# A change to a kernel

A Trainium2 kernel in Tile for eight cores. Each change is traced through the code before it is run; then its result is given, and at the end why.

## The inputs

From the reference program:

~~~python
kernel_name = 'mk_cond_seq_d2_seqx_r4_335717'
~~~

The reference program's inputs, by name, type and shape, before any split over the cores:

~~~text
x: bfloat16 [4, 512, 256]
cond_2048: bfloat16 [4, 512]
mask_BxSx1_fk1: bfloat16 [4, 512, 1]
mask_BxS_ff1: bfloat16 [4, 512]
L0_cond_ln_w: bfloat16 [256]
L0_cond_ln_b: bfloat16 [256]
L0_cond_Wq: bfloat16 [256, 256]
L0_cond_bq: bfloat16 [256]
L0_cond_Wk: bfloat16 [256, 256]
L0_cond_bk: bfloat16 [256]
L0_cond_Wv: bfloat16 [256, 256]
L0_cond_bv: bfloat16 [256]
L0_cond_W_emb: bfloat16 [512, 512]
L0_cond_b_emb: bfloat16 [512]
L0_cond_ln2_w: bfloat16 [256]
L0_cond_ln2_b: bfloat16 [256]
L0_cond_W_out: bfloat16 [256, 256]
L0_cond_b_out: bfloat16 [256]
L1_cond_norm_w: bfloat16 [256]
L1_cond_norm_b: bfloat16 [256]
L1_cond_q_w: bfloat16 [256, 256]
L1_cond_q_b: bfloat16 [256]
L1_cond_k_w: bfloat16 [256, 256]
L1_cond_k_b: bfloat16 [256]
L1_cond_v_w: bfloat16 [256, 256]
L1_cond_v_b: bfloat16 [256]
L1_cond_emb_w: bfloat16 [512, 512]
L1_cond_emb_b: bfloat16 [512]
L1_cond_sb_norm_w: bfloat16 [256]
L1_cond_sb_norm_b: bfloat16 [256]
L1_cond_out_w: bfloat16 [256, 256]
L1_cond_out_b: bfloat16 [256]
~~~

## The kernel

This version passes the check below.

~~~python
import concourse.bass as bass
from concourse import mybir
from concourse.libnrt import CoreAddress, get_dma_mask_from_physical
from concourse.replica_groups import logical_to_physical_core_id
BF = mybir.dt.bfloat16
F32 = mybir.dt.float32
ACTF = mybir.ActivationFunctionType
ALU = mybir.AluOpType
AX = mybir.AxisListType
PAIR = ("core_a", "core_b")
SHIFT = 40.0
RLO, RHI = 1e-30, 1e20
def input_shard_spec():
    return {
        "x": (PAIR, "hbm", None),
        "cond_2048": (PAIR, None),
        "mask_BxSx1_fk1": (PAIR, "hbm", None),
        "mask_BxS_ff1": (PAIR, "hbm"),
    }
def _phys(arm, rank):
    return logical_to_physical_core_id(arm.logical - arm.logical % 8 + rank, arm.node_id_4)
def _route(arm, rank):
    dst = _phys(arm, rank)
    a = CoreAddress.from_physical(dst)
    mask = get_dma_mask_from_physical(_phys(arm, arm.logical % 8), dst)
    return dict(pid=a.pnc, routing_id=a.rid, dma_engine_mask=mask)
def _to_rank0_total(arm):
    dst = _phys(arm, 0)
    return sum(bin(get_dma_mask_from_physical(_phys(arm, r), dst)).count("1") for r in range(8))
def kernel(tc, ins, outs):
    with tc.sbuf_pool(name="sb", bufs=1) as sb, tc.psum_pool(name="ps", bufs=1) as psp:
        _body(tc, ins, outs[0], sb, psp)
def _body(tc, ins, out, sb, psp):
    nc = tc.nc
    V, S, G, T = nc.vector, nc.scalar, nc.gpsimd, nc.tensor
    ET = mybir.EngineType
    count = [0]
    def sbt(shape, dt, name):
        return sb.tile(shape, dt, name=name, tag=name)
    def ps(bank, shape, dt=F32):
        count[0] += 1
        n = f"p{count[0]}"
        return psp.tile(shape, dt, name=n, tag=n, offset=bank * 2048)
    eb = sbt([128, 2, 4], F32, "eb")
    ap_ = sbt([128, 2, 128], BF, "ap")
    kp = sbt([128, 2, 2, 256], BF, "kp")
    ve = sbt([128, 4, 16, 17], BF, "ve")
    all0 = sbt([128, 8, 256], BF, "all0")
    all1 = sbt([128, 8, 256], BF, "all1")
    def col(name, n=2):
        t = sbt([128, n], BF, "c_" + name)
        nc.sync.dma_start(out=t[:], in_=ins[name].rearrange("(c p) -> p c", p=128))
        return t
    def row(name, n=256):
        t = sbt([128, n], BF, "r_" + name)
        nc.sync.dma_start(out=t[:], in_=ins[name].rearrange("(o n) -> o n", o=1).broadcast_to([128, n]))
        return t
    def wt(name, k=2, n=256):
        t = sbt([128, k, n], BF, "w_" + name)
        nc.sync.dma_start(out=t[:], in_=ins[name].rearrange("(c p) n -> p c n", p=128))
        return t
    x = sbt([128, 2, 256], BF, "x")
    nc.sync.dma_start(out=x[:], in_=ins["x"][0].rearrange("(t p) d -> p t d", p=128))
    lnw0 = col("L0_cond_ln_w")
    lnb0 = col("L0_cond_ln_b")
    cnd = sbt([128, 4], BF, "cnd")
    nc.sync.dma_start(out=cnd[:], in_=ins["cond_2048"][0].rearrange("(c p) -> p c", p=128))
    m0 = ins["mask_BxSx1_fk1"][0].rearrange("t o -> (t o)")
    mkb = sbt([128, 256], BF, "mkb")
    nc.sync.dma_start(out=mkb[:], in_=m0.rearrange("(o n) -> o n", o=1).broadcast_to([128, 256]))
    wk0 = wt("L0_cond_Wk")
    wq0 = wt("L0_cond_Wq")
    bq0 = row("L0_cond_bq")
    wv0 = wt("L0_cond_Wv")
    bv0 = row("L0_cond_bv")
    mkc0 = sbt([128, 2], BF, "mkc0")
    nc.sync.dma_start(out=mkc0[:], in_=m0.rearrange("(t p) -> p t", p=128))
    wemb0 = wt("L0_cond_W_emb", 4, 512)
    bemb0 = col("L0_cond_b_emb", 4)
    bout0 = row("L0_cond_b_out")
    ln2w0 = col("L0_cond_ln2_w")
    ln2b0 = col("L0_cond_ln2_b")
    wout0 = wt("L0_cond_W_out")
    lnw1 = col("L1_cond_norm_w")
    lnb1 = col("L1_cond_norm_b")
    wk1 = wt("L1_cond_k_w")
    wq1 = wt("L1_cond_q_w")
    qb1 = col("L1_cond_q_b")
    wv1 = wt("L1_cond_v_w")
    bv1 = row("L1_cond_v_b")
    mkc1 = sbt([128, 2], BF, "mkc1")
    nc.sync.dma_start(out=mkc1[:], in_=ins["mask_BxS_ff1"][0].rearrange("(t p) -> p t", p=128))
    wemb1 = wt("L1_cond_emb_w", 4, 512)
    bemb1 = row("L1_cond_emb_b", 512)
    ln2w1 = row("L1_cond_sb_norm_w")
    ln2b1 = row("L1_cond_sb_norm_b")
    bout1 = row("L1_cond_out_b")
    wout1 = wt("L1_cond_out_w")
    ident = sbt([128, 128], BF, "ident")
    G.memset(ident[:], 0.0)
    G.affine_select(out=ident[:], in_=ident[:], compare_op=ALU.not_equal, fill=1.0, base=0,
                    pattern=[[-1, 128]], channel_multiplier=1)
    zero = sbt([128, 512], BF, "zero")
    V.memset(zero[:], 0.0)
    ones = sbt([128, 128], BF, "ones")
    V.memset(ones[:], 1.0)
    mhalf = sbt([128, 1], F32, "mhalf")
    V.memset(mhalf[:], -0.5)
    bdm = sbt([128, 128], F32, "bdm")
    V.memset(bdm[:], 0.0)
    ind = sbt([128, 4], BF, "ind")
    V.memset(ind[:], 0.0)
    for j in range(4):
        V.memset(bdm[32 * j:32 * j + 32, 32 * j:32 * j + 32], 1.0)
        V.memset(ind[32 * j:32 * j + 32, j:j + 1], 1.0)
    par = sbt([128, 2], F32, "par")
    for i in range(2):
        V.tensor_reduce(par[:, i:i + 1], ident[:].rearrange("p (a b c) -> p a b c", a=4, b=2)[:, :, i, :],
                        AX.XY, ALU.add)
    cc_cm = tc.collective(replica_groups=[list(range(8))],
                          shared_outs=[eb[:, 1, :], ap_[:], kp[:, 1], ve[:, 2:4], all0[:], all1[:]], sems=6)
    cc = cc_cm.__enter__()
    def exchange(dst, src, sem):
        for arm in tc.SwitchCoreId([ET.Pool], n=128):
            cc.remote_dma(dst, src, remote_sem=cc.sems[sem], **_route(arm, (arm.logical % 8) ^ 1))
        cc.wait_inc(cc.sems[sem], 16, acquire=[dst])
    def warm(bank, k, n=512):
        d = ps(bank, [128, 512])
        for _ in range(k):
            T.matmul(d[:, 0:n], zero[:, 0:128], zero[:, 0:n], start=True, stop=True)
    def tof(eng, c, n, name):
        t = sbt([128, n], F32, name)
        if eng is S:
            S.copy(t[:], c)
        else:
            eng.tensor_copy(t[:], c)
        return t
    class Stats:
        def __init__(self, src, name, pr=slice(0, 128)):
            self.src, self.pr = src, pr
            self.st = sbt([128, 6], F32, name + "st")
            self.mv = sbt([128, 2], F32, name + "mv")
            self.rs = sbt([128, 1], F32, name + "rs")
        def bn(self):
            V.bn_stats(self.st[self.pr], self.src)
            return self
        def aggr(self):
            V.bn_aggr(self.mv[self.pr], self.st[self.pr])
            return self
        def rstd(self):
            V.tensor_scalar(self.mv[self.pr, 1:2], self.mv[self.pr, 1:2], 1e-5, None, ALU.add)
            G.tensor_tensor(self.rs[self.pr], self.mv[self.pr, 1:2], mhalf[self.pr], ALU.pow)
            return self
        def __getitem__(self, i):
            return (self.mv, self.rs)[i][self.pr]
    def stats(src, name):
        return Stats(src, name).bn().aggr().rstd()
    def norm(dst, src, ms):
        V.tensor_scalar(dst, src, ms[0][:, 0:1], ms[1], ALU.subtract, ALU.mult)
    with tc.manual_schedule(engines={ET.PE, ET.Activation, ET.DVE, ET.Pool}):
        warm(7, 9)
        lw0 = tof(S, lnw0[:], 2, "lw0")
        lb0 = tof(S, lnb0[:], 2, "lb0")
        cth = sbt([128, 4], F32, "cth")
        sc = sbt([128, 4], BF, "sc")
        scb = sbt([128, 4, 128], BF, "scb")
        S.activation(cth[:], cnd[:], ACTF.Tanh, scale=0.5)
        mbb = sbt([128, 256], F32, "mbb")
        S.activation(mbb[:], mkb[:], ACTF.Copy, bias=-1e6, scale=1e6)
        def ln_T(srcs, w, b, dst, nm, filler):
            h = sbt([128, 2, 256], BF, nm + "h")
            ms = [stats(srcs[t], f"{nm}{t}") for t in range(2)]
            p = [[ps(2 * t + d, [128, 128], BF) for d in range(2)] for t in range(2)]
            for t in range(2):
                norm(h[:, t, :], srcs[t], ms[t])
                for d in range(2):
                    T.transpose(p[t][d][:], h[:, t, d * 128:(d + 1) * 128], ident[:])
                filler(t)
            for t in range(2):
                tk = slice(t * 128, (t + 1) * 128)
                V.tensor_scalar(dst[:, 0, tk], p[t][0][:], w[:, 0:1], b[:, 0:1], ALU.mult, ALU.add)
                S.activation(dst[:, 1, tk], p[t][1][:], ACTF.Identity, bias=b[:, 1:2], scale=w[:, 1:2])
        x0 = sbt([128, 2, 256], BF, "x0")
        ln_T([x[:, 0, :], x[:, 1, :]], lw0, lb0, x0, "l0", lambda t: warm(7, 1))
        def proj_tok(p, w, xs, t, brow):
            T.matmul(p, ident[:], brow[:], start=True, stop=False)
            for d in range(2):
                T.matmul(p, xs[:, d, t * 128:(t + 1) * 128], w[:, d, :], start=False, stop=d == 1)
        G.tensor_scalar(cth[:], cth[:], 1.0, 0.5, ALU.add, ALU.mult)
        G.tensor_tensor(sc[:], cth[:], cnd[:], ALU.mult)
        mk0 = tof(G, mkc0[:], 2, "mk0")
        G.tensor_copy(scb[:], sc[:].unsqueeze(2).broadcast_to([128, 4, 128]))
        pkT = [ps(4 + c, [128, 256]) for c in range(2)]
        for t in range(2):
            for c in range(2):
                for d in range(2):
                    T.matmul(pkT[c][:, t * 128:(t + 1) * 128], wk0[:, d, c * 128:(c + 1) * 128],
                             x0[:, d, t * 128:(t + 1) * 128], start=d == 0, stop=d == 1)
        pq = [ps(6 + t, [128, 256]) for t in range(2)]
        pv = [ps(t, [128, 256]) for t in range(2)]
        for t in range(2):
            proj_tok(pq[t][:], wq0, x0, t, bq0)
        for t in range(2):
            proj_tok(pv[t][:], wv0, x0, t, bv0)
        kT = sbt([128, 2, 256], F32, "kT")
        kmx = sbt([128, 2], F32, "kmx")
        ekT = sbt([128, 2, 256], BF, "ekT")
        for c in range(2):
            V.tensor_tensor_reduce(kT[:, c, :], pkT[c][:], mbb[:], 1.0, -3e38, ALU.add, ALU.max, kmx[:, c:c + 1])
            V.tensor_scalar(eb[:, 0, c:c + 1], kmx[:, c:c + 1], -1.0, None, ALU.mult)
            S.activation(ekT[:, c, :], kT[:, c, :], ACTF.Exp, bias=eb[:, 0, c:c + 1], scale=1.0,
                         accum_out=eb[:, 0, 2 + c:3 + c])
        exchange(eb[:, 1, :], eb[:, 0, :], 0)
        qmx = sbt([128, 2, 8], F32, "qmx")
        qs = sbt([128, 2, 8, 32], F32, "qs")
        qe = sbt([128, 2, 256], BF, "qe")
        def qsub(t):
            pqt = pq[t][:].rearrange("p (h d) -> p h d", d=32)
            V.tensor_reduce(qmx[:, t, :], pqt, AX.X, ALU.max)
            V.tensor_tensor(qs[:, t], pqt, qmx[:, t, :].unsqueeze(2).broadcast_to([128, 8, 32]), ALU.subtract)
        pke = [ps(2 + c, [128, 2, 128], BF) for c in range(2)]
        ke = sbt([128, 2, 2, 128], BF, "ke")
        vv = sbt([128, 2, 256], BF, "vv")
        for c in range(2):
            for t in range(2):
                T.transpose(pke[c][:, t, :], ekT[:, c, t * 128:(t + 1) * 128], ident[:])
        qsub(0)
        S.activation(vv[:, 0, :], pv[0][:], ACTF.Copy, scale=mk0[:, 0:1])
        V.tensor_copy(ke[:, 0], pke[0][:])
        S.copy(ke[:, 1], pke[1][:])
        S.activation(vv[:, 1, :], pv[1][:], ACTF.Copy, scale=mk0[:, 1:2])
        qsub(1)
        pc0 = ps(5, [128, 4])
        pa = ps(4, [128, 2, 128])
        for g in range(2):
            for t in range(2):
                T.matmul(pa[:, g, :], ke[:, g, t, :], vv[:, t, g * 128:(g + 1) * 128], start=t == 0, stop=t == 1)
        for t in range(2):
            S.activation(qe[:, t, :], qs[:, t].rearrange("p h d -> p (h d)"), ACTF.Exp)
        ff = sbt([128, 2, 2], F32, "ff")
        tot = sbt([128, 2], F32, "tot")
        fs = sbt([128, 2, 2], F32, "fs")
        V.tensor_tensor(tot[:], eb[:, 0, 0:2], eb[:, 1, 0:2], ALU.min)
        V.tensor_tensor(ff[:], tot[:].unsqueeze(1).broadcast_to([128, 2, 2]), eb[:, :, 0:2], ALU.subtract)
        S.activation(ff[:], ff[:], ACTF.Exp)
        ao = sbt([128, 2, 128], BF, "ao")
        V.tensor_tensor(ao[:], pa[:], bdm[:].unsqueeze(1).broadcast_to([128, 2, 128]), ALU.mult)
        exchange(ap_[:], ao[:], 1)
        for j in range(4):
            for k in range(4):
                T.matmul(pc0[:, j:j + 1], wemb0[:, k, j * 128:(j + 1) * 128], sc[:, k:k + 1], start=k == 0, stop=k == 3)
        pqe = [ps(6 + g, [128, 256], BF) for g in range(2)]
        qeT = sbt([128, 2, 256], BF, "qeT")
        for g in range(2):
            for t in range(2):
                T.transpose(pqe[g][:, t * 128:(t + 1) * 128], qe[:, t, g * 128:(g + 1) * 128], ident[:])
        V.tensor_tensor(fs[:], ff[:], eb[:, :, 2:4], ALU.mult)
        V.tensor_tensor(tot[:], fs[:, 0, :], fs[:, 1, :], ALU.add)
        V.reciprocal(tot[:], tot[:])
        V.tensor_copy(qeT[:, 0, :], pqe[0][:])
        S.copy(qeT[:, 1, :], pqe[1][:])
        V.tensor_tensor(fs[:], ff[:], tot[:].unsqueeze(1).broadcast_to([128, 2, 2]), ALU.mult)
        pqs = ps(2, [128, 2, 2, 4])
        rq = sbt([128, 2, 2, 4], F32, "rq")
        for t in range(2):
            for g in range(2):
                T.matmul(pqs[:, t, g, :], qeT[:, g, t * 128:(t + 1) * 128], ind[:], start=True, stop=True)
        qT = sbt([128, 2, 2, 256], BF, "qT")
        for g in range(2):
            V.tensor_scalar(qT[:, 0, g, :], qeT[:, g, :], fs[:, 0, g:g + 1], None, ALU.mult)
        for g in range(2):
            V.tensor_scalar(qT[:, 1, g, :], qeT[:, g, :], fs[:, 1, g:g + 1], None, ALU.mult)
        V.reciprocal(rq[:], pqs[:])
        def cond_mm(wemb, bemb, bank):
            p = ps(bank, [128, 512])
            T.matmul(p[:], ident[:], bemb[:], start=True, stop=False)
            for k in range(4):
                T.matmul(p[:], scb[:, k, :], wemb[:, k, :], start=False, stop=k == 3)
            return p
        def cond_ab(p, w2, b2, nm):
            e = sbt([128, 512], F32, nm + "e")
            A = sbt([128, 256], F32, nm + "A")
            B = sbt([128, 256], F32, nm + "B")
            S.activation(e[:, 0:256], p[:, 0:256], ACTF.Copy, bias=1.0)
            S.copy(e[:, 256:512], p[:, 256:512])
            G.tensor_tensor(A[:], e[:, 0:256], w2[:], ALU.mult)
            G.tensor_tensor(B[:], e[:, 0:256], b2[:], ALU.mult)
            G.tensor_tensor(B[:], B[:], e[:, 256:512], ALU.add)
            return A, B
        xb = sbt([128, 2, 256], F32, "xb")
        for t in range(2):
            G.tensor_tensor(xb[:, t, :], x[:, t, :], bout0[:], ALU.add)
        e0 = sbt([128, 4], F32, "e0")
        A0 = sbt([128, 2], F32, "A0")
        B0 = sbt([128, 2], F32, "B0")
        V.tensor_tensor(e0[:], pc0[:], bemb0[:], ALU.add)
        G.tensor_scalar(A0[:], e0[:, 0:2], 1.0, None, ALU.add)
        G.tensor_tensor(B0[:], A0[:], ln2b0[:], ALU.mult)
        G.tensor_tensor(A0[:], A0[:], ln2w0[:], ALU.mult)
        G.tensor_tensor(B0[:], B0[:], e0[:, 2:4], ALU.add)
        py = [ps(t, [128, 2, 128]) for t in range(2)]
        for t in range(2):
            T.matmul(py[t][:].rearrange("p g l -> p (g l)"), zero[:, 0:128], zero[:, 0:256], start=True, stop=False,
                     skip_group_check=True)
        for t in range(2):
            for g in range(2):
                T.matmul(py[t][:, g, :], qT[:, 0, g, t * 128:(t + 1) * 128], ao[:, g, :], start=False, stop=False,
                         skip_group_check=True)
        for t in range(2):
            for g in range(2):
                T.matmul(py[t][:, g, :], qT[:, 1, g, t * 128:(t + 1) * 128], ap_[:, g, :], start=False, stop=True,
                         skip_group_check=True)
        class StyleU:
            def __init__(self, y, AB, nm, pr=slice(0, 128)):
                self.y, self.AB, self.pr = y, AB, pr
                self.ms = Stats(y, nm, pr)
                self.za = sbt([128, 256], F32, nm + "za")
                self.u = sbt([128, 256], BF, nm + "u")
            def center(self):
                V.scalar_tensor_tensor(self.za[self.pr], self.y, self.ms[0][:, 0:1], self.AB[0][self.pr],
                                       ALU.subtract, ALU.mult)
                return self
            def finish(self):
                V.scalar_tensor_tensor(self.u[self.pr], self.za[self.pr], self.ms[1], self.AB[1][self.pr],
                                       ALU.mult, ALU.add)
                return self.u
        def style_u(y, AB, nm):
            su = StyleU(y, AB, nm)
            su.ms.bn().aggr().rstd()
            return su.center()
        def style_tr(u, banks):
            pp = [ps(b, [128, 2, 128], BF) for b in banks]
            for p in pp:
                for d in range(2):
                    T.transpose(p[:, d, :], u[:, d * 128:(d + 1) * 128], ident[:])
            return pp
        def style_th(pp, nm):
            th = sbt([128, 2, 128], F32, nm + "t")
            S.activation(th[:], pp[0][:], ACTF.Tanh, scale=0.5)
            return th
        def style_out(pp, th, wout, bank, nm):
            hT = sbt([128, 2, 128], BF, nm + "hT")
            V.scalar_tensor_tensor(hT[:], th[:], 1.0, pp[1][:], ALU.add, ALU.mult)
            po = ps(bank, [128, 256])
            for d in range(2):
                T.matmul(po[:], hT[:, d, :], wout[:, d, :], start=d == 0, stop=d == 1)
            return po
        def residual(dst, po, base):
            V.scalar_tensor_tensor(dst, po[:], 0.5, base, ALU.mult, ALU.add)
        x1 = sbt([128, 2, 256], F32, "x1")
        yn = sbt([128, 2, 256], F32, "yn")
        def y_norm(t):
            V.tensor_tensor(yn[:, t, :].rearrange("p (h l) -> p h l", h=8),
                            py[t][:].rearrange("p g (h l) -> p (g h) l", h=4),
                            rq[:, t].rearrange("p g h -> p (g h)").unsqueeze(2).broadcast_to([128, 8, 32]), ALU.mult)
        zn = sbt([128, 2, 256], BF, "zn")
        h0 = sbt([128, 2, 2, 128], BF, "h0")
        po0 = [ps(4 + 3 * t, [128, 256]) for t in range(2)]
        def z_tail(t, ms):
            norm(zn[:, t, :], yn[:, t, :], ms)
            pz = [ps(b, [128, 128], BF) for b in ((2, 3), (5, 6))[t]]
            for d in range(2):
                T.transpose(pz[d][:], zn[:, t, d * 128:(d + 1) * 128], ident[:])
            for d in range(2):
                S.activation(h0[:, t, d, :], pz[d][:], ACTF.Silu, bias=B0[:, d:d + 1], scale=A0[:, d:d + 1])
            for d in range(2):
                T.matmul(po0[t][:], h0[:, t, d, :], wout0[:, d, :], start=d == 0, stop=d == 1)
        y_norm(0)
        ms0 = Stats(yn[:, 0, :], "s00").bn()
        y_norm(1)
        ms0.aggr().rstd()
        ms1 = Stats(yn[:, 1, :], "s01").bn().aggr().rstd()
        z_tail(0, ms0)
        z_tail(1, ms1)
        po0, po1 = po0
        junk = sbt([128, 1], F32, "junk")
        S.activation(junk[:], mhalf[:], ACTF.Exp)
        pc1 = cond_mm(wemb1, bemb1, 0)
        V.tensor_tensor(x1[:, 0, :], po0[:], xb[:, 0, :], ALU.add)
        lw1 = tof(G, lnw1[:], 2, "lw1")
        lb1 = tof(G, lnb1[:], 2, "lb1")
        mk1 = tof(G, mkc1[:], 2, "mk1")
        qbp = sbt([128, 2, 2], F32, "qbp")
        for c in range(2):
            for i in range(2):
                G.tensor_tensor(qbp[:, c, i:i + 1], qb1[:, c:c + 1], par[:, i:i + 1], ALU.mult)
        G.tensor_copy(ve[:, 0:2, :, 16], mkc1[:].unsqueeze(2).broadcast_to([128, 2, 16]))
        xo = sbt([128, 2, 256], BF, "xo")
        h1 = sbt([128, 2, 256], BF, "h1")
        pt = [[ps(b + d, [128, 128], BF) for d in range(2)] for b in (2, 5)]
        def l1_tr(t):
            for d in range(2):
                T.transpose(pt[t][d][:], h1[:, t, d * 128:(d + 1) * 128], ident[:])
        def l1_ev(t):
            tk = slice(t * 128, (t + 1) * 128)
            V.tensor_scalar(xo[:, 0, tk], pt[t][0][:], lw1[:, 0:1], lb1[:, 0:1], ALU.mult, ALU.add)
            S.activation(xo[:, 1, tk], pt[t][1][:], ACTF.Identity, bias=lb1[:, 1:2], scale=lw1[:, 1:2])
        m0_ = Stats(x1[:, 0, :], "l10").bn()
        V.tensor_tensor(x1[:, 1, :], po1[:], xb[:, 1, :], ALU.add)
        m0_.aggr().rstd()
        m1_ = Stats(x1[:, 1, :], "l11").bn().aggr().rstd()
        AB1 = cond_ab(pc1, ln2w1, ln2b1, "e1")
        norm(h1[:, 0, :], x1[:, 0, :], m0_)
        l1_tr(0)
        norm(h1[:, 1, :], x1[:, 1, :], m1_)
        l1_ev(0)
        l1_tr(1)
        l1_ev(1)
        def proj_T(bank, w, c):
            p = ps(bank, [128, 256])
            for d in range(2):
                T.matmul(p[:], w[:, d, c * 128:(c + 1) * 128], xo[:, d, :], start=d == 0, stop=d == 1)
            return p
        qp = sbt([128, 2, 2, 256], BF, "qp")
        def q_dve(p, c, i):
            V.tensor_scalar(qp[:, c, i, :], p[:], par[:, i:i + 1], qbp[:, c, i:i + 1], ALU.mult, ALU.add)
        def q_act(p, c, i):
            S.activation(qp[:, c, i, :], p[:], ACTF.Identity, bias=qbp[:, c, i:i + 1], scale=par[:, i:i + 1])
        pq0 = proj_T(7, wq1, 0)
        pq0b = proj_T(1, wq1, 0)
        pk0 = proj_T(4, wk1, 0)
        pk1 = proj_T(2, wk1, 1)
        q_dve(pq0, 0, 0)
        q_act(pq0b, 0, 1)
        S.copy(kp[:, 0, 0, :], pk0[:])
        S.copy(kp[:, 0, 1, :], pk1[:])
        exchange(kp[:, 1], kp[:, 0], 2)
        pq1 = proj_T(1, wq1, 1)
        fin = [sbt([128, 256], BF, f"fin{n}") for n in range(2)]
        units = ([(n, 0, 0, g) for n in range(2) for g in range(4)] + [(0, 0, 1, g) for g in range(4)] +
                 [(0, 1, c, g) for c in range(2) for g in range(4)] + [(1, 0, 1, g) for g in range(4)] +
                 [(1, 1, c, g) for c in range(2) for g in range(4)])
        groups = [units[i:i + 3] for i in range(0, 32, 3)]
        yb = [ps(n, [128, 16, 17]) for n in range(2)]
        pend = []
        def qk(i):
            us = groups[i]
            p = ps(5 - 3 * (i % 2), [128, 3, 2, 2, 128])
            P = sb.tile([128, 3, 2, 2, 128], BF, name=f"P{i}", tag="P", bufs=3)
            for mt in range(2):
                for s_, (nt, kh, c, g) in enumerate(us):
                    T.matmul(p[:, s_, mt, :, :], kp[32 * g:32 * g + 32, kh, c, mt * 128:(mt + 1) * 128],
                             qp[32 * g:32 * g + 32, c, :, nt * 128:(nt + 1) * 128], start=True, stop=True,
                             tile_position=(32 * g, 0))
            S.activation(P[:, 0:len(us)], p[:, 0:len(us)], ACTF.Exp, bias=-SHIFT)
            return P
        def av(i, P):
            for s_, (nt, kh, c, g) in enumerate(groups[i]):
                for j in range(2):
                    h = 8 * c + 2 * g + j
                    for mt in range(2):
                        T.matmul(yb[nt][:, h, :], P[:, s_, mt, j, :], ve[:, 2 * kh + mt, h, :], start=False,
                                 stop=kh == 1 and mt == 1, skip_group_check=True)
        def yzero(nt):
            T.matmul(yb[nt][:].rearrange("p h l -> p (h l)"), zero[:, 0:128], zero[:, 0:272], start=True, stop=False,
                     skip_group_check=True)
        xb1 = sbt([128, 2, 256], F32, "xb1")
        y1 = sbt([128, 2, 256], F32, "y1")
        ry = sbt([128, 2, 16], F32, "ry")
        okt = sbt([128, 36], F32, "okt")
        flag = [sbt([1, 1], mybir.dt.int32, f"flag{nt}") for nt in range(2)]
        def range_ok(nt):
            lo = 16 - 16 * nt
            cl = sbt([128, 16], F32, f"cl{nt}")
            okr = sbt([128, 1], F32, f"okr{nt}")
            okb = sbt([128, 1], BF, f"okb{nt}")
            V.tensor_scalar(cl[:], ry[:, nt, :], RLO, RHI, ALU.max, ALU.min)
            if nt == 0:
                mm = sbt([128, 4], F32, "mm")
                V.tensor_tensor(mm[:], ve[:, :, 0, 16], ve[:, :, 0, 16], ALU.mult)
                V.tensor_tensor(okt[:, 32:36], mm[:], ve[:, :, 0, 16], ALU.is_equal)
            V.tensor_tensor(okt[:, lo:lo + 16], cl[:], ry[:, nt, :], ALU.is_equal)
            V.tensor_reduce(okr[:], okt[:, lo:36], AX.X, ALU.min)
            V.tensor_copy(okb[:], okr[:])
            return okb
        def flag_mm(okb, bank):
            pf = ps(bank, [1, 1])
            T.matmul(pf[:], okb[:], ones[:, 0:1], start=True, stop=True)
            return pf
        def set_flag(nt, pf):
            V.tensor_scalar(flag[nt][:], pf[:], 127.5, None, ALU.is_lt)
        def slow_path():
            mb = sbt([128, 4], F32, "mb")
            mh = sbt([128, 2, 4], BF, "mh")
            V.tensor_scalar(mb[:], ve[:, :, 0, 16], 1.0, 1e6, ALU.subtract, ALU.mult)
            V.tensor_copy(mh[:, 0], mb[:])
            V.tensor_tensor(mh[:, 1], mb[:], mh[:, 0], ALU.subtract)
            dg = sbt([128, 2, 4, 128], BF, "dg")
            pm = ps(7, [128, 512])
            for i in range(2):
                V.tensor_tensor(dg[:, i], ident[:].unsqueeze(1).broadcast_to([128, 4, 128]),
                                mh[:, i].unsqueeze(2).broadcast_to([128, 4, 128]), ALU.mult)
                T.matmul(pm[:], ones[:], dg[:, i].rearrange("p m n -> p (m n)"), start=i == 0, stop=i == 1)
            mbs = sbt([128, 512], F32, "mbs")
            V.tensor_copy(mbs[:], pm[:])
            mx = sbt([128, 2, 16], F32, "mx")
            for h in range(16):
                c, g, j = h // 8, h // 2 % 4, h % 2
                for nt in range(2):
                    pS = ps(2 + nt, [128, 512])
                    T.matmul(pS[:], qp[32 * g:32 * g + 32, c, j, nt * 128:(nt + 1) * 128],
                             kp[32 * g:32 * g + 32, :, c, :], start=True, stop=True, tile_position=(32 * g, 0))
                    sS = sb.tile([128, 512], F32, name=f"sS{h}{nt}", tag="sS", bufs=2)
                    V.tensor_tensor_reduce(sS[:], pS[:], mbs[:], 1.0, -3e38, ALU.add, ALU.max, mx[:, nt, h:h + 1])
            V.tensor_scalar(mx[:], mx[:], -1.0, None, ALU.mult)
            mxs = sbt([128, 2, 4, 2, 16], BF, "mxs")
            for b in range(4):
                V.tensor_copy(mxs[:, :, b, 0], mx[:])
                V.tensor_tensor(mxs[:, :, b, 1], mx[:], mxs[:, :, b, 0], ALU.subtract)
            pmt = ps(4, [128, 2, 128], BF)
            for nt in range(2):
                T.transpose(pmt[:, nt, :], mxs[:, nt].rearrange("p b i h -> p (b i h)"), ident[:])
            mT = sbt([128, 256], BF, "mT")
            V.tensor_copy(mT[:], pmt[:].rearrange("p t n -> p (t n)"))
            sel = sbt([128, 16], F32, "sel")
            V.tensor_reduce(sel[:], ident[:].rearrange("p (b h) -> p h b", b=8), AX.X, ALU.add)
            mr = sbt([128, 16, 256], BF, "mr")
            V.tensor_tensor(mr[:], mT[:].unsqueeze(1).broadcast_to([128, 16, 256]),
                            sel[:].unsqueeze(2).broadcast_to([128, 16, 256]), ALU.mult)
            vp = sbt([128, 4, 16, 32], BF, "vp")
            V.memset(vp[:], 0.0)
            V.memset(vp[:, :, :, 16], 1.0)
            V.tensor_copy(vp[:, :, :, 0:16], ve[:, :, :, 0:16])
            yT = sbt([128, 4, 256], BF, "yT")
            pyt = [ps(nt, [128, 4, 4, 32], BF) for nt in range(2)]
            for p in range(8):
                c, g, k = p // 4, p % 4, p % 2
                if k == 0:
                    pY = ps(5 + p // 2 % 2, [128, 512])
                for m in range(4):
                    kh, mt = m // 2, m % 2
                    pT = ps(2 + m % 2, [128, 512])
                    T.matmul(pT[:], kp[32 * g:32 * g + 32, kh, c, mt * 128:(mt + 1) * 128],
                             qp[32 * g:32 * g + 32, c, :, :].rearrange("p j n -> p (j n)"), start=True, stop=False,
                             tile_position=(32 * g, 0))
                    T.matmul(pT[:], ones[32 * g:32 * g + 32, :],
                             mr[32 * g:32 * g + 32, 2 * p:2 * p + 2, :].rearrange("p j n -> p (j n)"),
                             start=False, stop=True, tile_position=(32 * g, 0))
                    pe = sb.tile([128, 512], BF, name=f"pe{p}{m}", tag="pe", bufs=2)
                    S.activation(pe[:], pT[:], ACTF.Exp, bias=mb[:, m:m + 1])
                    T.matmul(pY[64 * k:64 * k + 64, :], vp[:, m, 2 * p:2 * p + 2, :].rearrange("p j l -> p (j l)"), pe[:],
                             start=m == 0, stop=m == 3, tile_position=(0, 64 * k))
                for j in range(2):
                    pr = slice(64 * k + 32 * j, 64 * k + 32 * j + 32)
                    V.tensor_copy(yT[pr, p // 2, :], pY[pr, 256 * j:256 * j + 256])
                if k == 1:
                    for nt in range(2):
                        T.transpose(pyt[nt][:, p // 2].rearrange("p k l -> p (k l)"),
                                    yT[:, p // 2, nt * 128:(nt + 1) * 128], ident[:])
            for nt in range(2):
                yn_ = pyt[nt][:].rearrange("p q k l -> p (q k) l")
                rs = sbt([128, 16], F32, f"slr{nt}")
                V.reciprocal(rs[:], yn_[:, :, 16])
                V.tensor_tensor(y1[:, nt, :].rearrange("p (h l) -> p h l", h=16), yn_[:, :, 0:16],
                                rs[:].unsqueeze(2).broadcast_to([128, 16, 16]), ALU.mult)
                us = style_u(y1[:, nt, :], AB1, f"sl{nt}").finish()
                pp = style_tr(us, (7,)) * 2
                th = style_th(pp, f"sl{nt}")
                po = style_out(pp, th, wout1, 2, f"sl{nt}")
                residual(fin[nt][:], po, xb1[:, nt, :])
        def tail_norm(nt):
            V.reciprocal(ry[:, nt, :], yb[nt][:, :, 16])
            V.tensor_tensor(y1[:, nt, :].rearrange("p (h l) -> p h l", h=16), yb[nt][:, :, 0:16],
                            ry[:, nt, :].unsqueeze(2).broadcast_to([128, 16, 16]), ALU.mult)
            return style_u(y1[:, nt, :], AB1, f"s1{nt}")
        def send(nt, cond):
            dst = (all0, all1)[nt]
            for arm in tc.SwitchCoreId([ET.Pool], n=128):
                with tc.If(cond):
                    cc.rebase()
                    cc.remote_dma(dst[:, arm.logical % 8, :], fin[nt][:], remote_sem=cc.sems[4 + nt], **_route(arm, 0))
        def settle(nt):
            dst = (all0, all1)[nt]
            for arm in tc.SwitchCoreId([ET.Pool], n=128):
                if arm.logical % 8 == 0:
                    cc.wait_inc(cc.sems[4 + nt], _to_rank0_total(arm), acquire=[dst[:]])
        Ps = {0: qk(0), 1: qk(1)}
        for i in range(2):
            q_dve(pq1, 1, i)
        pvb = ps(0, [128, 2, 256])
        pv1 = [pvb[:, t, :] for t in range(2)]
        for t in range(2):
            proj_tok(pv1[t], wv1, xo, t, bv1)
        for t in range(2):
            V.tensor_scalar(ve[:, t, :, 0:16], pv1[t].rearrange("p (h l) -> p h l", h=16), mk1[:, t:t + 1], None,
                            ALU.mult)
        exchange(ve[:, 2:4], ve[:, 0:2], 3)
        last = len(groups) - 1
        done0 = max(i for i, g in enumerate(groups) if any(u[0] == 0 for u in g))
        for i in range(len(groups)):
            if i == done0 + 2:
                u0 = fu.finish()
                pz = style_tr(u0, (0,)) * 2
                th0 = style_th(pz, "s10")
            if i + 2 <= last:
                Ps[i + 2] = qk(i + 2)
            if i == 0:
                yzero(0)
                yzero(1)
            if i == done0 + 3:
                po = style_out(pz, th0, wout1, 0, "s10")
                residual(fin[0][:], po, xb1[:, 0, :])
                set_flag(0, flag_mm(okb0, 0))
                fl0 = nc.values_load(flag[0][:], engines=[ET.Pool], min_val=0, max_val=1)
                send(0, fl0 == 0)
            av(i, Ps.pop(i))
            if i == 2:
                for t in range(2):
                    G.tensor_tensor(xb1[:, t, :], x1[:, t, :], bout1[:], ALU.add)
            if i == done0:
                fu = tail_norm(0)
                okb0 = range_ok(0)
        fu = tail_norm(1)
        u1 = fu.finish()
        okb1 = range_ok(1)
        S.activation(junk[:], mhalf[:], ACTF.Silu)
        warm(2, 5)
        ppt = style_tr(u1, (3,))
        pf1 = flag_mm(okb1, 5)
        hT1 = sbt([128, 2, 128], BF, "hT1")
        S.activation(hT1[:], ppt[0][:], ACTF.Silu)
        set_flag(1, pf1)
        po = ps(4, [128, 256])
        for d in range(2):
            T.matmul(po[:], hT1[:, d, :], wout1[:, d, :], start=d == 0, stop=d == 1)
        V.tensor_tensor(fin[1][:], po[:], xb1[:, 1, :], ALU.add)
        fl1 = nc.values_load(flag[1][:], engines=[ET.Pool], min_val=0, max_val=1)
        send(1, fl1 == 0)
        fl = nc.values_load(flag[1][:], engines=[ET.PE, ET.Activation, ET.DVE, ET.Pool], min_val=0, max_val=1)
        with tc.If(fl == 1):
            slow_path()
        for nt in range(2):
            send(nt, (fl0, fl)[nt] == 1)
            settle(nt)
    cc_cm.__exit__(None, None, None)
    ov = out.rearrange("b (h t p) d -> t p (b h) d", h=2, t=2)
    pid = nc.sync.partition_id()
    with tc.If(pid == 0):
        for nt in range(2):
            nc.sync.dma_start(out=ov[nt], in_=(all0, all1)[nt][:])
~~~

## The check

Each version is built for the chip and then run in the instruction-level simulator with its race detector on. The run must end, and the outputs must be finite and agree with the reference within bounds. A version can fail by a data race, a semaphore race, a deadlock, NaN or inf, wrong values, a read of memory that it has not written, or a refusal by the build. The simulator fills memory that was never written with NaN and refuses most reads of bytes that still belong to an earlier tile. Tile gives a tile its slot at its first write; tiles of one tag take their slots in the order in which the code first writes them, while other ready work may be reordered; a deadlock over slots is found when the kernel is built.

## Change 1, to the kernel above

~~~diff
--- before.py
+++ after.py
@@ -118,7 +118,7 @@
         V.tensor_reduce(par[:, i:i + 1], ident[:].rearrange("p (a b c) -> p a b c", a=4, b=2)[:, :, i, :],
                         AX.XY, ALU.add)
     cc_cm = tc.collective(replica_groups=[list(range(8))],
-                          shared_outs=[eb[:, 1, :], ap_[:], kp[:, 1], ve[:, 2:4], all0[:], all1[:]], sems=6)
+                          shared_outs=[eb[:, 1, :], ap_[:], kp[:, 1], ve[:, 2:4], all0[:], all1[:]], sems=7)
     cc = cc_cm.__enter__()
     def exchange(dst, src, sem):
         for arm in tc.SwitchCoreId([ET.Pool], n=128):
@@ -356,13 +356,14 @@
         zn = sbt([128, 2, 256], BF, "zn")
         h0 = sbt([128, 2, 2, 128], BF, "h0")
         po0 = [ps(4 + 3 * t, [128, 256]) for t in range(2)]
-        def z_tail(t, ms):
+        pz0 = [[ps(b, [128, 128], BF) for b in bs] for bs in ((2, 3), (5, 6))]
+        def z_tr(t, ms):
             norm(zn[:, t, :], yn[:, t, :], ms)
-            pz = [ps(b, [128, 128], BF) for b in ((2, 3), (5, 6))[t]]
-            for d in range(2):
-                T.transpose(pz[d][:], zn[:, t, d * 128:(d + 1) * 128], ident[:])
-            for d in range(2):
-                S.activation(h0[:, t, d, :], pz[d][:], ACTF.Silu, bias=B0[:, d:d + 1], scale=A0[:, d:d + 1])
+            for d in range(2):
+                T.transpose(pz0[t][d][:], zn[:, t, d * 128:(d + 1) * 128], ident[:])
+        def z_out(t):
+            for d in range(2):
+                S.activation(h0[:, t, d, :], pz0[t][d][:], ACTF.Silu, bias=B0[:, d:d + 1], scale=A0[:, d:d + 1])
             for d in range(2):
                 T.matmul(po0[t][:], h0[:, t, d, :], wout0[:, d, :], start=d == 0, stop=d == 1)
         y_norm(0)
@@ -370,8 +371,10 @@
         y_norm(1)
         ms0.aggr().rstd()
         ms1 = Stats(yn[:, 1, :], "s01").bn().aggr().rstd()
-        z_tail(0, ms0)
-        z_tail(1, ms1)
+        z_tr(0, ms0)
+        z_tr(1, ms1)
+        z_out(0)
+        z_out(1)
         po0, po1 = po0
         junk = sbt([128, 1], F32, "junk")
         S.activation(junk[:], mhalf[:], ACTF.Exp)
@@ -426,59 +429,82 @@
         S.copy(kp[:, 0, 1, :], pk1[:])
         exchange(kp[:, 1], kp[:, 0], 2)
         pq1 = proj_T(1, wq1, 1)
-        fin = [sbt([128, 256], BF, f"fin{n}") for n in range(2)]
-        units = ([(n, 0, 0, g) for n in range(2) for g in range(4)] + [(0, 0, 1, g) for g in range(4)] +
-                 [(0, 1, c, g) for c in range(2) for g in range(4)] + [(1, 0, 1, g) for g in range(4)] +
-                 [(1, 1, c, g) for c in range(2) for g in range(4)])
-        groups = [units[i:i + 3] for i in range(0, 32, 3)]
-        yb = [ps(n, [128, 16, 17]) for n in range(2)]
-        pend = []
+        fin = [sbt([128, 256], BF, f"fin{n}") for n in range(4)]
+        chunks = [(0, 0, 128), (1, 0, 64), (1, 64, 64)]
+        order = [(0, 0, 0), (1, 0, 0), (0, 0, 1), (1, 0, 1), (0, 1, 0), (0, 1, 1), (1, 1, 0), (1, 1, 1),
+                 (2, 0, 0), (2, 0, 1), (2, 1, 0), (2, 1, 1)]
+        units = [(ch, kh, c, g) for ch, kh, c in order for g in range(4)]
+        groups, cap, used = [[]], 3, 0
+        for u in units:
+            w = 4 * chunks[u[0]][2]
+            if used + w > 512 * cap:
+                groups.append([])
+                cap, used = 5 - cap, 0
+            groups[-1].append((used, u))
+            used += w
+        last = len(groups) - 1
+        done = [max(i for i, gr in enumerate(groups) if any(u[0] == ch for _, u in gr)) for ch in range(3)]
+        yb = [ps(n, [128, 16, 17]) for n in (0, 1, 0)]
         def qk(i):
-            us = groups[i]
-            p = ps(5 - 3 * (i % 2), [128, 3, 2, 2, 128])
-            P = sb.tile([128, 3, 2, 2, 128], BF, name=f"P{i}", tag="P", bufs=3)
+            odd = i % 2
+            n = max(o + 4 * chunks[u[0]][2] for o, u in groups[i])
+            p = ps(5 - 2 * odd, [128, 1536 - 512 * odd])
+            P = sb.tile([128, 1536], BF, name=f"P{i}", tag="P", bufs=3)
             for mt in range(2):
-                for s_, (nt, kh, c, g) in enumerate(us):
-                    T.matmul(p[:, s_, mt, :, :], kp[32 * g:32 * g + 32, kh, c, mt * 128:(mt + 1) * 128],
-                             qp[32 * g:32 * g + 32, c, :, nt * 128:(nt + 1) * 128], start=True, stop=True,
+                for o, (ch, kh, c, g) in groups[i]:
+                    nt, t0, w = chunks[ch]
+                    T.matmul(p[:, o + 2 * w * mt:o + 2 * w * (mt + 1)],
+                             kp[32 * g:32 * g + 32, kh, c, mt * 128:(mt + 1) * 128],
+                             qp[32 * g:32 * g + 32, c, :, nt * 128 + t0:nt * 128 + t0 + w], start=True, stop=True,
                              tile_position=(32 * g, 0))
-            S.activation(P[:, 0:len(us)], p[:, 0:len(us)], ACTF.Exp, bias=-SHIFT)
+            S.activation(P[:, 0:n], p[:, 0:n], ACTF.Exp, bias=-SHIFT)
             return P
         def av(i, P):
-            for s_, (nt, kh, c, g) in enumerate(groups[i]):
+            for o, (ch, kh, c, g) in groups[i]:
+                nt, t0, w = chunks[ch]
                 for j in range(2):
                     h = 8 * c + 2 * g + j
                     for mt in range(2):
-                        T.matmul(yb[nt][:, h, :], P[:, s_, mt, j, :], ve[:, 2 * kh + mt, h, :], start=False,
-                                 stop=kh == 1 and mt == 1, skip_group_check=True)
-        def yzero(nt):
-            T.matmul(yb[nt][:].rearrange("p h l -> p (h l)"), zero[:, 0:128], zero[:, 0:272], start=True, stop=False,
+                        a = o + w * (2 * mt + j)
+                        T.matmul(yb[ch][t0:t0 + w, h, :], P[:, a:a + w], ve[:, 2 * kh + mt, h, :], start=False,
+                                 stop=kh == 1 and mt == 1, skip_group_check=True, tile_position=(0, t0))
+        def yzero(ch):
+            T.matmul(yb[ch][:].rearrange("p h l -> p (h l)"), zero[:, 0:128], zero[:, 0:272], start=True, stop=False,
                      skip_group_check=True)
         xb1 = sbt([128, 2, 256], F32, "xb1")
         y1 = sbt([128, 2, 256], F32, "y1")
         ry = sbt([128, 2, 16], F32, "ry")
         okt = sbt([128, 36], F32, "okt")
-        flag = [sbt([1, 1], mybir.dt.int32, f"flag{nt}") for nt in range(2)]
-        def range_ok(nt):
-            lo = 16 - 16 * nt
-            cl = sbt([128, 16], F32, f"cl{nt}")
-            okr = sbt([128, 1], F32, f"okr{nt}")
-            okb = sbt([128, 1], BF, f"okb{nt}")
-            V.tensor_scalar(cl[:], ry[:, nt, :], RLO, RHI, ALU.max, ALU.min)
-            if nt == 0:
-                mm = sbt([128, 4], F32, "mm")
-                V.tensor_tensor(mm[:], ve[:, :, 0, 16], ve[:, :, 0, 16], ALU.mult)
-                V.tensor_tensor(okt[:, 32:36], mm[:], ve[:, :, 0, 16], ALU.is_equal)
-            V.tensor_tensor(okt[:, lo:lo + 16], cl[:], ry[:, nt, :], ALU.is_equal)
+        cl = sbt([128, 2, 16], F32, "cl")
+        V.memset(okt[:], 1.0)
+        flag = [sbt([1, 1], mybir.dt.int32, f"flag{n}") for n in range(2)]
+        def part(ch):
+            nt, t0, w = chunks[ch]
+            return nt, slice(t0, t0 + w)
+        def range_clip(ch):
+            nt, pr = part(ch)
+            V.tensor_scalar(cl[pr, nt, :], ry[pr, nt, :], RLO, RHI, ALU.max, ALU.min)
+        def range_eq(ch):
+            nt, pr = part(ch)
+            V.tensor_tensor(okt[pr, 16 - 16 * nt:32 - 16 * nt], cl[pr, nt, :], ry[pr, nt, :], ALU.is_equal)
+        def mask_eq():
+            mm = sbt([128, 4], F32, "mm")
+            V.tensor_tensor(mm[:], ve[:, :, 0, 16], ve[:, :, 0, 16], ALU.mult)
+            V.tensor_tensor(okt[:, 32:36], mm[:], ve[:, :, 0, 16], ALU.is_equal)
+        def range_min(lo):
+            okr = sbt([128, 1], F32, f"okr{lo}")
             V.tensor_reduce(okr[:], okt[:, lo:36], AX.X, ALU.min)
+            return okr
+        def range_bf(okr, lo):
+            okb = sbt([128, 1], BF, f"okb{lo}")
             V.tensor_copy(okb[:], okr[:])
             return okb
         def flag_mm(okb, bank):
             pf = ps(bank, [1, 1])
             T.matmul(pf[:], okb[:], ones[:, 0:1], start=True, stop=True)
             return pf
-        def set_flag(nt, pf):
-            V.tensor_scalar(flag[nt][:], pf[:], 127.5, None, ALU.is_lt)
+        def set_flag(n, pf):
+            V.tensor_scalar(flag[n][:], pf[:], 127.5, None, ALU.is_lt)
         def slow_path():
             mb = sbt([128, 4], F32, "mb")
             mh = sbt([128, 2, 4], BF, "mh")
@@ -557,23 +583,51 @@
                 pp = style_tr(us, (7,)) * 2
                 th = style_th(pp, f"sl{nt}")
                 po = style_out(pp, th, wout1, 2, f"sl{nt}")
-                residual(fin[nt][:], po, xb1[:, nt, :])
-        def tail_norm(nt):
-            V.reciprocal(ry[:, nt, :], yb[nt][:, :, 16])
-            V.tensor_tensor(y1[:, nt, :].rearrange("p (h l) -> p h l", h=16), yb[nt][:, :, 0:16],
-                            ry[:, nt, :].unsqueeze(2).broadcast_to([128, 16, 16]), ALU.mult)
-            return style_u(y1[:, nt, :], AB1, f"s1{nt}")
-        def send(nt, cond):
-            dst = (all0, all1)[nt]
+                residual(fin[2 + nt][:], po, xb1[:, nt, :])
+        def y_recip(ch):
+            nt, pr = part(ch)
+            V.reciprocal(ry[pr, nt, :], yb[ch][pr, :, 16])
+        def y_scale(ch):
+            nt, pr = part(ch)
+            w = pr.stop - pr.start
+            V.tensor_tensor(y1[pr, nt, :].rearrange("p (h l) -> p h l", h=16), yb[ch][pr, :, 0:16],
+                            ry[pr, nt, :].unsqueeze(2).broadcast_to([w, 16, 16]), ALU.mult)
+            return StyleU(y1[pr, nt, :], AB1, f"s1{ch}", pr)
+        def u_tr(ch, u, bank):
+            nt, pr = part(ch)
+            w = pr.stop - pr.start
+            pz = ps(bank, [128, 2, w], BF)
+            for d in range(2):
+                T.transpose(pz[:, d, :], u[pr, d * 128:(d + 1) * 128], ident[pr, pr])
+            return pz
+        def w_out(ch, hT, bank):
+            nt, pr = part(ch)
+            po = ps(bank, [128, 256])
+            for d in range(2):
+                T.matmul(po[pr], hT[:, d, :], wout1[:, d, :], start=d == 0, stop=d == 1, tile_position=(0, pr.start))
+            return po
+        def silu_out(ch, pz, bank):
+            nt, pr = part(ch)
+            hT = sbt([128, 2, pr.stop - pr.start], BF, f"hT{ch}")
+            S.activation(hT[:], pz[:], ACTF.Silu)
+            po = w_out(ch, hT, bank)
+            return po
+        def add_x(ch, po):
+            nt, pr = part(ch)
+            V.tensor_tensor(fin[nt][pr], po[pr], xb1[pr, nt, :], ALU.add)
+        def send(chs, cond, off=0):
             for arm in tc.SwitchCoreId([ET.Pool], n=128):
                 with tc.If(cond):
                     cc.rebase()
-                    cc.remote_dma(dst[:, arm.logical % 8, :], fin[nt][:], remote_sem=cc.sems[4 + nt], **_route(arm, 0))
-        def settle(nt):
-            dst = (all0, all1)[nt]
+                    for ch in chs:
+                        nt, pr = part(ch)
+                        cc.remote_dma((all0, all1)[nt][pr, arm.logical % 8, :], fin[nt + off][pr],
+                                      remote_sem=cc.sems[4 + ch], **_route(arm, 0))
+        def settle(ch):
+            nt, pr = part(ch)
             for arm in tc.SwitchCoreId([ET.Pool], n=128):
                 if arm.logical % 8 == 0:
-                    cc.wait_inc(cc.sems[4 + nt], _to_rank0_total(arm), acquire=[dst[:]])
+                    cc.wait_inc(cc.sems[4 + ch], _to_rank0_total(arm), acquire=[(all0, all1)[nt][pr]])
         Ps = {0: qk(0), 1: qk(1)}
         for i in range(2):
             q_dve(pq1, 1, i)
@@ -585,56 +639,77 @@
             V.tensor_scalar(ve[:, t, :, 0:16], pv1[t].rearrange("p (h l) -> p h l", h=16), mk1[:, t:t + 1], None,
                             ALU.mult)
         exchange(ve[:, 2:4], ve[:, 0:2], 3)
-        last = len(groups) - 1
-        done0 = max(i for i, g in enumerate(groups) if any(u[0] == 0 for u in g))
-        for i in range(len(groups)):
-            if i == done0 + 2:
-                u0 = fu.finish()
-                pz = style_tr(u0, (0,)) * 2
-                th0 = style_th(pz, "s10")
+        dA, dB, dC = done
+        for i in range(last + 1):
+            if i == dA + 2:
+                pzA = u_tr(0, suA.finish(), 2)
+                thA = style_th([pzA], "s10")
             if i + 2 <= last:
                 Ps[i + 2] = qk(i + 2)
             if i == 0:
                 yzero(0)
                 yzero(1)
-            if i == done0 + 3:
-                po = style_out(pz, th0, wout1, 0, "s10")
-                residual(fin[0][:], po, xb1[:, 0, :])
-                set_flag(0, flag_mm(okb0, 0))
-                fl0 = nc.values_load(flag[0][:], engines=[ET.Pool], min_val=0, max_val=1)
-                send(0, fl0 == 0)
             av(i, Ps.pop(i))
             if i == 2:
                 for t in range(2):
                     G.tensor_tensor(xb1[:, t, :], x1[:, t, :], bout1[:], ALU.add)
-            if i == done0:
-                fu = tail_norm(0)
-                okb0 = range_ok(0)
-        fu = tail_norm(1)
-        u1 = fu.finish()
-        okb1 = range_ok(1)
+            if i == dA:
+                y_recip(0)
+                suA = y_scale(0)
+                suA.ms.bn().aggr().rstd()
+                suA.center()
+                range_clip(0)
+                mask_eq()
+                range_eq(0)
+                okb0 = range_bf(range_min(16), 16)
+                yzero(2)
+            if i == dB:
+                y_recip(1)
+                suB = y_scale(1)
+                suB.ms.bn().aggr().rstd()
+                suB.center()
+                range_clip(1)
+                range_eq(1)
+                set_flag(0, flag_mm(okb0, 2))
+                poA = style_out([pzA, pzA], thA, wout1, 2, "s10")
+                residual(fin[0][:], poA, xb1[:, 0, :])
+                flA = nc.values_load(flag[0][:], engines=[ET.Pool], min_val=0, max_val=1)
+                send([0], flA == 0)
+                uB = suB.finish()
+            if i == last - 1:
+                pzB = u_tr(1, uB, 1)
         S.activation(junk[:], mhalf[:], ACTF.Silu)
-        warm(2, 5)
-        ppt = style_tr(u1, (3,))
+        poB = silu_out(1, pzB, 2)
+        y_recip(2)
+        range_clip(2)
+        suC = y_scale(2)
+        range_eq(2)
+        suC.ms.bn()
+        okr = range_min(0)
+        suC.ms.aggr()
+        okb1 = range_bf(okr, 0)
+        suC.ms.rstd()
         pf1 = flag_mm(okb1, 5)
-        hT1 = sbt([128, 2, 128], BF, "hT1")
-        S.activation(hT1[:], ppt[0][:], ACTF.Silu)
+        suC.center()
         set_flag(1, pf1)
-        po = ps(4, [128, 256])
-        for d in range(2):
-            T.matmul(po[:], hT1[:, d, :], wout1[:, d, :], start=d == 0, stop=d == 1)
-        V.tensor_tensor(fin[1][:], po[:], xb1[:, 1, :], ALU.add)
+        add_x(1, poB)
+        pzC = u_tr(2, suC.finish(), 3)
+        poC = silu_out(2, pzC, 4)
+        add_x(2, poC)
         fl1 = nc.values_load(flag[1][:], engines=[ET.Pool], min_val=0, max_val=1)
-        send(1, fl1 == 0)
+        send([1, 2], fl1 == 0)
         fl = nc.values_load(flag[1][:], engines=[ET.PE, ET.Activation, ET.DVE, ET.Pool], min_val=0, max_val=1)
         with tc.If(fl == 1):
             slow_path()
-        for nt in range(2):
-            send(nt, (fl0, fl)[nt] == 1)
-            settle(nt)
+        send([0], flA == 1, 2)
+        settle(0)
+        send([1, 2], fl == 1, 2)
+        settle(1)
+        settle(2)
     cc_cm.__exit__(None, None, None)
     ov = out.rearrange("b (h t p) d -> t p (b h) d", h=2, t=2)
     pid = nc.sync.partition_id()
     with tc.If(pid == 0):
-        for nt in range(2):
-            nc.sync.dma_start(out=ov[nt], in_=(all0, all1)[nt][:])
+        nc.sync.dma_start(out=ov[0], in_=all0[:])
+        for a in (0, 64):
+            nc.sync.dma_start(out=ov[1][a:a + 64], in_=all1[a:a + 64])
~~~

### Trace

1. Hunks in order.
 - `sems=6` becomes 7.
 - `z_tail` is split into `z_tr` and `z_out`, with `pz0` in banks 2, 3, 5, 6.
 - `fin` grows to four tiles. Work is cut into `chunks` of 128, 64 and 64 tokens, `groups` alternate 1536 and 1024 columns, and `yb` sits in banks 0, 1, 0.
 - `qk` uses `ps(5 - 2 * odd, ...)`. `av` writes `yb[ch][t0:t0 + w]` with `tile_position=(0, t0)`.
 - Range checks become partition-sliced helpers over `okt`, `cl`, `ry`, `flag`.
 - `slow_path` writes `fin[2 + nt]`. New helpers are `y_recip`, `y_scale`, `u_tr`, `w_out`, `silu_out`, `add_x`; `send` and `settle` go by chunk with `cc.sems[4 + ch]`.
 - The main loop and the tail are rewritten, with small tiles in banks 1 to 5.
 - The output of `all1` is two DMAs.

2. Semaphores. Exchanges use 0 to 3 and chunks use 4, 5, 6, so seven suffice. Each chunk is sent once by each rank: the fast send runs on flag 0, the slow send on flag 1. `flag[1]` is computed from `okt[:, 0:36]`, which contains the columns 16:36 of `flag[0]`, so `flA == 1` implies `fl == 1`, and `slow_path` has then filled `fin[2]`. That closes.

3. `z_tr`/`z_out`. Both halves transpose before either Silu. Banks 2, 3, 5, 6 hold the four transposes and `po0` uses 4 and 7, all distinct. `h0` is written before its matmul reads it. Closed.

4. Groups by hand. Chunk 0 units are 512 columns, the others 256.
 - G0: three of chunk 0. G1: one of chunk 0 and two of chunk 1. G2: two of chunk 1 and two of chunk 0. G3: two of chunk 0.
 - G4: four of chunk 1 and one of chunk 0. G5: two, G6: three, G7: two, all of chunk 0. The chunk 0 sum is 3+1+2+2+1+2+3+2 = 16.
 - G8: six of chunk 1. G9: two of chunk 1 and two of chunk 2. G10: six, G11: four, G12: four of chunk 2, making 14 plus the 2 of G9 = 16.
 Hence `last` = 12, `dA` = 7, `dB` = 9, `dC` = 12.

5. Banks of `qk`. Even groups hold 1536 fp32 at bank 5, so banks 5 to 7; odd ones 1024 at bank 3, so banks 3 and 4. Does one matmul cross a bank? Chunk 0 pieces are 256 columns at multiples of 256, and the others 128 at multiples of 128 inside a 256-column unit. No piece straddles column 512. Bank 2 is left for the small tiles.

6. `av` for chunk 1 writes `yb[1][0:64]`, and for chunk 2 `yb[2][64:128]`; `tile_position` (0, 64) agrees with the output's start partition, as the Trainium skill's tensor-engine page requires. The first chunk 2 product is in G9, and `yzero(2)` is issued at i = 7, after the reads of `yb[0]` by `y_recip(0)` and `y_scale(0)`. The zeroing matmul uses `start=True` over all 272 columns and all quadrants, so the bits are set and the later products add. Bank 0 closes, because `yb[0]` has no later reader.

7. Loop at i = 7. `okt` was set to 1.0, `mask_eq` and `range_eq(0)` fill columns 16:36, and `okb0` is made. `suA` is centred. Nothing writes bank 2 yet.

8. Loop at i = 9, start. `i == dA + 2` holds: `pzA = u_tr(0, suA.finish(), 2)` writes a [128, 2, 128] bf16 tile at bank 2, byte offset 4096. `thA = style_th([pzA], "s10")` reads it on ScalarE. Then `qk(11)` and `av(9)` go out, away from bank 2.

9. Loop at i = 9, end. `i == dB` also holds, in the same trip. The lines in order are:
 `set_flag(0, flag_mm(okb0, 2))`
 `poA = style_out([pzA, pzA], thA, wout1, 2, "s10")`
 `flag_mm` does `pf = ps(bank, [1, 1])`, also at offset 4096, and its matmul is the first write. Question: is `pzA` dead by then? No. `style_out` runs `V.scalar_tensor_tensor(hT[:], th[:], 1.0, pp[1][:], ...)` with `pp[1]` being `pzA`, and that line follows the flag. Two live tiles therefore claim one bank.

10. Who waits on whom. `pf` can take bytes from 4096 only when `pzA` is released, which depends on all accessors of `pzA`, the VectorE `hT` instruction among them. `hT` stands after `set_flag` in the code, and `tc.manual_schedule(engines={ET.PE, ET.Activation, ET.DVE, ET.Pool})` keeps DVE in that order. `set_flag` reads `pf[:]`, so it needs the `pf` matmul. The cycle is: `pf` matmul waits for `hT`, `hT` stands behind `set_flag`, `set_flag` waits for the `pf` matmul. The old order ran `style_out` before `flag_mm`, with `hT` already issued, so the cycle is new.

11. Might the pair miss each other in bytes? `pzA` covers bytes 0 to 511 of bank 2 and `pf` bytes 0 to 3, and PSUM tiles are padded to one bank. They overlap either way. Unique tags do not help, since both carry the same `offset`. Nothing in the lines lets `hT` overtake `set_flag` on VectorE's strict FIFO queue.

12. Remaining places. `poA` in bank 2 follows both `pf` and `pzA` in order and adds no further cycle. `pzB` in bank 1 at i = 11 follows the reads of `yb[1]` at i = 9. `poB` takes bank 2 after `residual`. `pf1` at bank 5 follows G12's Exp, `pzC` at bank 3 and `poC` at bank 4 follow G11's Exp. `ident[pr, pr]` starts at partition 64 as does `u[pr]`. `hT` for chunk 2 spans 128 partitions with 64 columns, and the output starts at partition 64 with column tile 64. These all close.

13. Weighing. The semaphores, group packing, `yb` accumulation and tail banks hold. The bank 2 reuse at i = 9 is independent of timing and is met while slots are assigned, before any simulation. If the slot were granted without waiting, the read of `pzA` would instead hit bytes given to `pf`, but the release rule points to the wait. The forecast is a deadlock over the bank 2 slot, found at build.

Verdict before the run: it deadlocks (chance of passing: 5 in 100).

### Result

The version deadlocked.

~~~text
concourse.bass_interp.DeadlockException: Deadlock detected!
Tile p56_1364 (needed by I-1365, InstMatmult from kernel.py::504) is waiting for a slot of tag 'p56' (without tag= or offset=, a tile's tag is its name) of pool 'ps' (bufs=1); live tiles on the bytes of that tag's free slots: p54_1318.
If tiles on the same bytes must be live at the same time, give one of them other bytes, for example with offset= or a larger ring window.
Core 0, ins I-1366, InstTensorScalarPtr from kernel.py::507 deadlocked waiting for instruction I-1365, InstMatmult from kernel.py::504 to complete in instruction I-1366
Core 0, ins I-1368, InstTensorScalarPtr from kernel.py::343 deadlocked waiting for instruction I-1366, InstTensorScalarPtr from kernel.py::507 to start in instruction I-1368
Core 0, ins I-1370, InstMatmult from kernel.py::346 deadlocked waiting for instruction I-1368, InstTensorScalarPtr from kernel.py::343 to complete in instruction I-1370
Core 0, ins I-1370, InstMatmult from kernel.py::346 deadlocked waiting for instruction I-1365, InstMatmult from kernel.py::504 to start in instruction I-1370
Core 0, ins I-1371, InstMatmult from kernel.py::346 deadlocked waiting for instruction I-1368, InstTensorScalarPtr from kernel.py::343 to complete in instruction I-1371
Core 0, ins I-1371, InstMatmult from kernel.py::346 deadlocked waiting for instruction I-1370, InstMatmult from kernel.py::346 to start in instruction I-1371
Core 0, ins I-1372, InstTensorScalarPtr from kernel.py::349 deadlocked waiting for instruction I-1371, InstMatmult from kernel.py::346 to complete in instruction I-1372
Core 0, ins I-1372, InstTensorScalarPtr from kernel.py::349 deadlocked waiting for instruction I-1368, InstTensorScalarPtr from kernel.py::343 to start in instruction I-1372
Core 0, ins I-1374, InstTensorLoad from kernel.py::676 deadlocked waiting for instruction I-1366, InstTensorScalarPtr from kernel.py::507 to complete in instruction I-1374
[cut]
~~~

## Trying a fix

Step 10 found it: p56_1364 is `pf`, p54_1318 is `pzA`; matmul I-1365 needs `hT` I-1368, queued behind `set_flag` I-1366, which needs I-1365. `pf` needs bytes whose last reader precedes it: bank 1, free after `y_scale(1)` until `pzB`.

~~~diff
--- before.py
+++ after.py
@@ -671,5 +671,5 @@
                 range_clip(1)
                 range_eq(1)
-                set_flag(0, flag_mm(okb0, 2))
+                set_flag(0, flag_mm(okb0, 1))
                 poA = style_out([pzA, pzA], thA, wout1, 2, "s10")
                 residual(fin[0][:], poA, xb1[:, 0, :])
~~~

Bank 1's `yb[1]` is last read by `y_scale(1)`, before `set_flag` on VectorE, so `pf` waits for nothing later. `pzB` follows two trips on and waits only for `set_flag`; `poA` waits only for `hT`. No tile grows. The remaining risk is what the deadlock hid: two 256-column units from different row tiles now share a bank in `qk`, the half-partition tail, and two sends after one `rebase`. Chance of passing: 77 in 100.

The patched version failed with a data race.

~~~text
concourse.bass_interp.WorkerRaceCondition: Worker process crashed during simulation: 1 (exit code 1), 2 (exit code 1), 3 (exit code 1), 4 (exit code 1), 5 (exit code 1), 6 (exit code 1), 7 (exit code 1), 8 (exit code 1)
Worker 1 raised bass_rust.PsumBankConflict: PSUM bank conflict (core 0): PE WRITE(p43_926) and the earlier PE WRITE(p43_926) both use PSUM bank 4, partitions 0-31, and nothing orders them: the earlier instruction is PE instruction #224 and engine PE is only synchronized with PE instructions through #200. PSUM collision: two Tensor Engine matmuls from different row tiles (stationary operands at SBUF partitions 0 and 32, tiling mode 32x128) write the same PSUM bank quadrant (partitions 0-127 and 0-127) without ordering. The PE array runs different row tiles of one tiling mode concurrently; on tr [cut]
[cut]
~~~

### A second try, on top of the first

The first fault is gone: the version builds and runs, and a second one that it hid shows. On core 0 two PE writes to p43_926 meet in bank 4, from row tiles at partitions 0 and 32. In G1, `ps(5 - 2 * odd, ...)` starts at bank 3: chunk 0's g=3 fills it, and the 256-column units (1, 0, 0, 0) and (1, 0, 0, 1) share bank 4 with tile positions 0 and 32. Halved chunks in `order` with `g` innermost repeat this in every such bank. A bank needs one `g`: pair c=0 with c=1, each pair filling 512 columns. G1 then reads `qp[:, 1]`, so `q_dve(pq1, 1, i)` must precede `qk`. The message is cut, but the named row tiles suffice.

~~~diff
--- before.py
+++ after.py
@@ -432,7 +432,7 @@
         fin = [sbt([128, 256], BF, f"fin{n}") for n in range(4)]
         chunks = [(0, 0, 128), (1, 0, 64), (1, 64, 64)]
-        order = [(0, 0, 0), (1, 0, 0), (0, 0, 1), (1, 0, 1), (0, 1, 0), (0, 1, 1), (1, 1, 0), (1, 1, 1),
-                 (2, 0, 0), (2, 0, 1), (2, 1, 0), (2, 1, 1)]
-        units = [(ch, kh, c, g) for ch, kh, c in order for g in range(4)]
+        order = [(0, 0, (0,)), (1, 0, (0, 1)), (0, 0, (1,)), (0, 1, (0,)), (0, 1, (1,)), (1, 1, (0, 1)),
+                 (2, 0, (0, 1)), (2, 1, (0, 1))]
+        units = [(ch, kh, c, g) for ch, kh, cs in order for g in range(4) for c in cs]
         groups, cap, used = [[]], 3, 0
         for u in units:
@@ -629,7 +629,7 @@
                 if arm.logical % 8 == 0:
                     cc.wait_inc(cc.sems[4 + ch], _to_rank0_total(arm), acquire=[(all0, all1)[nt][pr]])
-        Ps = {0: qk(0), 1: qk(1)}
         for i in range(2):
             q_dve(pq1, 1, i)
+        Ps = {0: qk(0), 1: qk(1)}
         pvb = ps(0, [128, 2, 256])
         pv1 = [pvb[:, t, :] for t in range(2)]
~~~

Every pair starts at a multiple of 512 and never splits, so each bank sees one row tile. The 32 bank loads still make 13 groups, with `dA` 7, `dB` 9, `last` 12 and chunk 2 first in G9, after `yzero(2)`. `q_dve` reads only the earlier `pq1`, `par` and `qbp`, so no cycle forms. The risk left is the unreached tail: column tiles at 64, transposes of 64 partitions and paired sends. Chance of passing: 82 in 100.

The patched version passed the check.

The run confirms that both patches together pass the check; the patched version was not run on a chip. They cure both faults: `pf` has free bytes, and within a group each `qk` bank has one row tile. Moving `q_dve` was tested only with the new `order`. Given up is `qk(1)`'s independence of `q_dve`. By the lines, `flag_mm` could instead have stayed in bank 2 behind `residual`; that was not run.

## Why change 1 failed

Deadlock: a tile takes its slot at its first write, once the last use of earlier tiles on those bytes is done, and `tc.manual_schedule` keeps the DVE order. The rule comes from the message and the statement of the check. The kernel before the change also shared one bank among these tiles, bank 0, but there `style_out` and `residual` stood before `flag_mm`.

Race: two TensorE writes from different row tiles of one tiling mode may not meet unordered in one PSUM bank and quadrant. The second message states this, and the Trainium skill's page on PSUM leaves that ordering to software. Tile adds nothing beyond queue order there. Before the change each unit had 2 x 2 x 128 = 512 fp32 columns, one whole bank, so no two values of `g` met in a bank within a group. Units of half that width, in an order with `g` innermost, put two values of `g` in one bank.

On a chip. The build stops while the instructions are being ordered, so no program exists and nothing reaches a chip.

The trace in hindsight. The forecast was right. Steps 9 and 10 decided it. Recounted, step 4 holds: 16 units of chunk 0, `dA` 7, `dB` 9, `last` 12; the patched version keeps these three indices. Step 7's "Nothing writes bank 2 yet" holds for the loop alone, since `pk1 = proj_T(2, wk1, 1)` wrote that bank before it; the finding does not rest on that. The result settles the doubt in step 13 over whether the slot waits. Step 13 also says that the group packing holds, and the first try's run refutes it: step 5 asked only whether one matmul crosses a bank, not which row tiles share one. The semaphores and tail banks of steps 2 and 12 could not run in the failing version; the patched version keeps those lines and passes.

To carry over. When a change places a small PSUM tile in a bank by fixed offset under a manual schedule, list every tile still live there and check that none of its remaining uses waits, through data or through the order of an engine, for an instruction that needs the new tile. When it narrows the pieces packed into a bank, check also that no two matmuls from different row tiles of one tiling mode write the same bank and quadrant with nothing to order them; one row tile per bank is one way to ensure it.
